# Restaging of the FFN weight loads and splits: one quarter of w1 per staging buffer in block 0, all of w2 through the hidden-ring buffer into block 1, and the start constants' views rehomed

A Trainium2 kernel in raw Bass, reviewed for correctness before it was run.

## The reference

~~~python
import numpy as np
import jax
import jax.numpy as jnp
def _softmax(x, axis=-1):
    return jax.nn.softmax(x, axis=axis)
def _gelu(x):
    return jax.nn.gelu(x, approximate=True)
def _silu(x):
    return jax.nn.silu(x)
def _sigmoid(x):
    return jax.nn.sigmoid(x)
def _layernorm(x, axis=-1, eps=1e-05):
    m = jnp.mean(x, axis=axis, keepdims=True)
    v = jnp.var(x, axis=axis, keepdims=True)
    return (x - m) / jnp.sqrt(v + eps)
def _scatter_add(tgt, idx, src, axis=0):
    return tgt.at[idx].add(src)
def _segment_sum(src, seg, n):
    return jax.ops.segment_sum(src, seg, n)
kernel_name = 'mk_adj_ffn_d1_adj_r2_b35186'
def setup_inputs(seed: int=0):
    np.random.seed(seed)
    _w = jnp.asarray
    def _rec_inputs():
        import jax
        import jax.numpy as jnp
        _gk = jax.random.key(seed)
        x = -8.776e-05 + 1 * jax.random.normal(jax.random.fold_in(_gk, 1), (10000, 128), jnp.float32)
        _w = (1.0 + jnp.arange(10000, dtype=jnp.float32)) ** (-0.5)
        _w = _w / _w.mean()
        _pij = jnp.clip(0.0002 * _w[:, None] * _w[None, :], 0.0, 1.0)
        _a = jax.random.uniform(jax.random.fold_in(_gk, 2), (10000, 10000)) < _pij
        _a = jnp.logical_or(_a, jnp.eye(10000, dtype=bool))
        _af = _a.astype(jnp.float32)
        _af = _af * jax.random.uniform(jax.random.fold_in(_gk, 3), (10000, 10000), jnp.float32, 0.05, 1)
        adj = _af
        return (x, adj)
    x, adj = _rec_inputs()
    def _L0_gnn_setup():
        import jax, jax.numpy as jnp
        import numpy as np
        N_USER = 10000
        N_ITEM = 10000
        HID = 128
        key = jax.random.key(seed)
        k1, k2, k3, k4, k5, k6, k7 = jax.random.split(key, 7)
        scale = 1.0 / np.sqrt(HID)
        return {'user_feat': jax.random.normal(k1, (N_USER, HID), dtype=jnp.float32), 'item_feat': jax.random.normal(k2, (N_ITEM, HID), dtype=jnp.float32), 'adj': jax.random.uniform(k3, (N_USER, N_ITEM), dtype=jnp.float32), 'W_item': jax.random.uniform(k4, (HID, HID), dtype=jnp.float32, minval=-scale, maxval=scale), 'b_item': jax.random.uniform(k5, (HID,), dtype=jnp.float32, minval=-scale, maxval=scale), 'W_user': jax.random.uniform(k6, (HID, HID), dtype=jnp.float32, minval=-scale, maxval=scale), 'b_user': jax.random.uniform(k7, (HID,), dtype=jnp.float32, minval=-scale, maxval=scale)}
    _L0_gnn_all = _L0_gnn_setup()
    _L0_gnn_in = {k: v for k, v in _L0_gnn_all.items() if k in ('item_feat', 'W_item', 'b_item', 'W_user', 'b_user')}
    del _L0_gnn_all
    def _L0_ffn_setup():
        import jax, jax.numpy as jnp
        import numpy as np
        D_MODEL = 128
        EXPERT_DIM = 256
        NUM_EXPERTS = 8
        TOP_K = 2
        SEQ_LEN = 1024
        BATCH = 2
        key = jax.random.key(seed)
        ks = jax.random.split(key, 8)
        s = 0.02
        x = jax.random.normal(ks[0], (SEQ_LEN, BATCH, D_MODEL), dtype=jnp.float32)
        Wg = jax.random.normal(ks[1], (D_MODEL, NUM_EXPERTS), dtype=jnp.float32) * s
        bg = jax.random.normal(ks[2], (NUM_EXPERTS,), dtype=jnp.float32) * s
        bias = jnp.zeros((NUM_EXPERTS,), dtype=jnp.float32)
        W1 = jax.random.normal(ks[3], (NUM_EXPERTS, D_MODEL, EXPERT_DIM), dtype=jnp.float32) * s
        b1 = jax.random.normal(ks[4], (NUM_EXPERTS, EXPERT_DIM), dtype=jnp.float32) * s
        W2 = jax.random.normal(ks[5], (NUM_EXPERTS, EXPERT_DIM, D_MODEL), dtype=jnp.float32) * s
        b2 = jax.random.normal(ks[6], (NUM_EXPERTS, D_MODEL), dtype=jnp.float32) * s
        return {'x': x, 'Wg': Wg, 'bg': bg, 'bias': bias, 'W1': W1, 'b1': b1, 'W2': W2, 'b2': b2}
    _L0_ffn_all = _L0_ffn_setup()
    _L0_ffn_in = {k: v for k, v in _L0_ffn_all.items() if k in ('Wg', 'bg', 'bias', 'W1', 'b1', 'W2', 'b2')}
    del _L0_ffn_all
    return {'x': x, 'adj': adj, 'L0_gnn_item_feat': _L0_gnn_in['item_feat'], 'L0_gnn_W_item': _L0_gnn_in['W_item'], 'L0_gnn_b_item': _L0_gnn_in['b_item'], 'L0_gnn_W_user': _L0_gnn_in['W_user'], 'L0_gnn_b_user': _L0_gnn_in['b_user'], 'L0_ffn_Wg': _L0_ffn_in['Wg'], 'L0_ffn_bg': _L0_ffn_in['bg'], 'L0_ffn_bias': _L0_ffn_in['bias'], 'L0_ffn_W1': _L0_ffn_in['W1'], 'L0_ffn_b1': _L0_ffn_in['b1'], 'L0_ffn_W2': _L0_ffn_in['W2'], 'L0_ffn_b2': _L0_ffn_in['b2']}
def reference(x, adj, L0_gnn_item_feat, L0_gnn_W_item, L0_gnn_b_item, L0_gnn_W_user, L0_gnn_b_user, L0_ffn_Wg, L0_ffn_bg, L0_ffn_bias, L0_ffn_W1, L0_ffn_b1, L0_ffn_W2, L0_ffn_b2):
    import jax
    import jax.numpy as jnp
    def _L0_gnn_ref(user_feat, item_feat, adj, W_item, b_item, W_user, b_user):
        import jax, jax.numpy as jnp
        import numpy as np
        N_USER = 10000
        N_ITEM = 10000
        HID = 128
        h = item_feat @ W_item.T + b_item
        b = user_feat @ W_user.T + b_user
        return jax.nn.relu(adj @ h + b)
    def _L0_ffn_ref(x, Wg, bg, bias, W1, b1, W2, b2):
        import jax, jax.numpy as jnp
        import numpy as np
        D_MODEL = 128
        EXPERT_DIM = 256
        NUM_EXPERTS = 8
        TOP_K = 2
        SEQ_LEN = 1024
        BATCH = 2
        x_flat = x.reshape(-1, D_MODEL)
        gate_logits = x_flat @ Wg + bg + bias
        topk_vals, topk_idx = jax.lax.top_k(gate_logits, TOP_K)
        topk_w = jax.nn.softmax(topk_vals, axis=-1)
        combine = (jax.nn.one_hot(topk_idx, NUM_EXPERTS, dtype=x.dtype) * topk_w[..., None]).sum(axis=1)
        h = jax.nn.relu(jnp.einsum('td,edh->teh', x_flat, W1) + b1)
        y = jnp.einsum('teh,ehd->ted', h, W2) + b2
        out = jnp.einsum('ted,te->td', y, combine)
        return out.reshape(x.shape)
    x = x + _L0_gnn_ref(_layernorm(x, axis=-1), L0_gnn_item_feat, adj, L0_gnn_W_item, L0_gnn_b_item, L0_gnn_W_user, L0_gnn_b_user)
    x = x + _L0_ffn_ref(_layernorm(x, axis=-1)[None], L0_ffn_Wg, L0_ffn_bg, L0_ffn_bias, L0_ffn_W1, L0_ffn_b1, L0_ffn_W2, L0_ffn_b2)[0]
    return x
_drawn_inputs = setup_inputs
def setup_inputs(seed=0):
    import zlib
    import numpy as np
    out = dict(_drawn_inputs(seed))
    spreads = {'L0_ffn_bias': (0.0, 0.319)}
    factors = {'L0_ffn_bg': 23.505, 'L0_ffn_b1': 23.149, 'L0_ffn_b2': 4.498}
    for name, (base, spread) in spreads.items():
        noise = np.random.default_rng([zlib.crc32(name.encode()), seed]).standard_normal(out[name].shape)
        drawn = base * np.exp(spread * noise) if base else spread * noise
        out[name] = jnp.asarray(drawn.astype(out[name].dtype))
    for name, factor in factors.items():
        out[name] = (out[name] * factor).astype(out[name].dtype)
    return out
~~~

## The kernel before

This version passed the check below.

Parts that the change does not touch are left out, as marked.

~~~python
from contextlib import ExitStack
import concourse.bass as bass
from concourse import mybir
F32 = mybir.dt.float32
F32R = mybir.dt.float32r
U32 = mybir.dt.uint32
ALU = mybir.AluOpType
ACT = mybir.ActivationFunctionType
P = 128
N = 10000
D = 128
E = 8
H = 256
HC = E * H // P
BLOCK = 512
FULL = N // BLOCK
LAST = N - FULL * BLOCK
BLOCKS = FULL + 1
Q = 4
assert LAST > 0 and BLOCK == Q * P and LAST % (2 * Q) == 0
TILES = -(-N // P)
CHUNKS = [2] * 39 + [1]
CH = len(CHUNKS)
FIRST = [sum(CHUNKS[:c]) for c in range(CH + 1)]
RING, LO_RING = 5, 4
AHEAD_HI, AHEAD_LO = 4, 3
assert sum(CHUNKS) == TILES and CH % RING == 0 and CH % LO_RING == 0
GROUPS = -(-TILES // 4)
HR = 4
SR = 3
ITEMS = HR - 1
H_AHEAD = 3
H_MADE = [4 * (g - H_AHEAD) + 2 for g in range(GROUPS)]
QUARTER = HC * P // 4
EPS = 1e-5
TAIL = N - (TILES - 1) * P
QUAD = 32
assert 0 < TAIL <= QUAD and P == 4 * QUAD
CR = 4 * E
TURN_X1, TURN_LN, GATE, TURN_C, TURN_X, USER = 5, 13, 20, 29, 60, 70
LAYER1 = [31 + 4 * k for k in range(HC)]
LATE = [50 + round(3.67 * k) for k in range(HC)]
TO_SPLIT, TO_LAYER2 = 5, 15
W_SPLIT = [c + i for c in (12, 22) for i in range(4)]
W_LOAD = [c - 7 for c in W_SPLIT]
LOAD_X, LOAD_XT = 13, 33
assert LAYER1[-1] - TILES < TURN_LN and LATE[-1] - TILES < TURN_C < LAYER1[0]
assert max(LAYER1[-1], LATE[-1]) + TO_LAYER2 < TILES + LAYER1[0] + TO_LAYER2
C_ID, C_WU, C_WG, C_B1, C_BU, C_IOTA, C_END = 0, 128, 256, 264, 280, 281, 313
S_WI, S_B2, S_B2_LOW, S_SIGN, S_BG, S_BIAS, S_END = 0, 128, 256, 384, 385, 417, 449
def chunk_of(slot):
    return next(c for c in range(CH) if slot < FIRST[c + 1])
def width(b):
    return LAST if isinstance(b, int) and b == BLOCKS - 1 else BLOCK
def layer1_slots(b, age):
    late = isinstance(b, int) and b - age == FULL - 1
    return [s - (age - 1) * TILES for s in (LATE if late else LAYER1)]
def result_chunk(b):
    return chunk_of(layer1_slots(b, 2)[-1] + TO_LAYER2)
def build(nc, adjT, adjT_last, itemT, x, x_last, xT, xT_last, w1, w2, consts, item_bias, selectors, start,
          outT, outT_last):
    with ExitStack() as ctx:
        def sb(name, shape, dt=F32):
            return ctx.enter_context(nc.sbuf_tensor(name, shape, dt))
        def ps(name):
            return ctx.enter_context(nc.psum_tensor(name, [P, BLOCK], F32))
        def sem(name):
            return ctx.enter_context(nc.semaphore(name))
        raw = sb("raw", [P, RING, max(CHUNKS) * BLOCK])
        adj_hi = sb("adj_hi", [P, RING, max(CHUNKS) * BLOCK], F32R)
        adj_lo = sb("adj_lo", [P, LO_RING, max(CHUNKS) * BLOCK], F32R)
        h_hi = sb("h_hi", [P, TILES, D], F32R)
        h_lo = sb("h_lo", [P, TILES, D], F32R)
        w1_hi = sb("w1_hi", [P, HC * P], F32R)
        w1_lo = sb("w1_lo", [P, HC * P], F32R)
        w2_hi = sb("w2_hi", [P, HC * P], F32R)
        w2_lo = sb("w2_lo", [P, HC * P], F32R)
        cst = sb("cst", [P, C_END])
        gate_bias = sb("gate_bias", [P, Q, E])
        wg_parts = sb("wg_parts", [P, 2, E], F32R)
        select = sb("select", [CR, E, P], F32R)
        b2_both = sb("b2_both", [CR, D], F32R)
        rows = sb("rows", [P, Q, D])
        cols = sb("cols", [P, BLOCK])
        xT_sb = sb("xT_sb", [P, BLOCK])
        x1T = sb("x1T", [P, BLOCK])
        x1T_old = sb("x1T_old", [P, BLOCK])
        out_sb = sb("out_sb", [P, BLOCK])
        w_raw = [x1T_old, out_sb, x1T, cols]
        ln_hi = sb("ln_hi", [P, BLOCK], F32R)
        ln_lo = sb("ln_lo", [P, BLOCK], F32R)
        pre = sb("pre", [P, 2, BLOCK])
        hid_sb = sb("hid_sb", [P, HR, BLOCK])
        hid_hi = sb("hid_hi", [P, SR, BLOCK], F32R)
        hid_lo = sb("hid_lo", [P, SR, BLOCK], F32R)
        stats = sb("stats", [P, 2, Q, 6])
        moments = sb("moments", [P, 2, Q, 2])
        var_eps = sb("var_eps", [P, 2, Q])
        rstd = sb("rstd", [P, 2, Q])
        shift = sb("shift", [P, 2, Q])
        spacer = sb("spacer", [1, 1])
        minus_half = sb("minus_half", [P, Q])
        logits = sb("logits", [P, Q, E])
        top = sb("top", [P, Q, 8])
        top_at = sb("top_at", [P, Q, 8], U32)
        top_f = sb("top_f", [P, Q, 2])
        gap = sb("gap", [P, Q])
        egap = sb("egap", [P, Q])
        den = sb("den", [P, Q])
        wt = sb("wt", [P, 2, Q])
        hot = sb("hot", [P, 2, Q, E])
        comb = sb("comb", [P, Q, E])
        comb_hi = sb("comb_hi", [P, Q, E], F32R)
        comb_two = sb("comb_two", [P, Q, 2, 2 * E])
        combT = sb("combT", [CR, BLOCK], F32R)
        ident = cst[:, C_ID:C_ID + P]
        wuT = cst[:, C_WU:C_WU + D]
        wg = cst[:, C_WG:C_WG + E]
        b1 = cst[:, C_B1:C_B1 + HC]
        b_user = cst[:, C_BU:C_BU + 1]
        iota = cst[:, C_IOTA:C_IOTA + Q * E].rearrange("p (q e) -> p q e", q=Q)
        wiT = xT_sb[:, S_WI:S_WI + D]
        b2_raw = xT_sb[0:CR, S_B2:S_B2 + D]
        b2_low = xT_sb[0:CR, S_B2_LOW:S_B2_LOW + D]
        b2_sign = xT_sb[0:CR, S_SIGN:S_SIGN + 1]
        bg = xT_sb[:, S_BG:S_BG + Q * E].rearrange("p (q e) -> p q e", q=Q)
        bias = xT_sb[:, S_BIAS:S_BIAS + Q * E].rearrange("p (q e) -> p q e", q=Q)
        item_bc = hid_sb[:, ITEMS, :]
        acc = ps("acc")
        y = ps("y")
        hid = [ps(f"hid{i}") for i in range(2)]
        wgt = [ps(f"wgt{i}") for i in range(2)]
        turn_a = ps("turn_a")
        turn_b = ps("turn_b")
        start_loaded = sem("start_loaded")
        bias_loaded = sem("bias_loaded")
        const_loaded = sem("const_loaded")
        select_loaded = sem("select_loaded")
        item_loaded = [sem(f"item_loaded{i}") for i in range(ITEMS)]
        w_loaded = [sem(f"w_loaded{i}") for i in range(4)]
        select_made = sem("select_made")
        small_made = sem("small_made")
        half_made = sem("half_made")
        h_made = sem("h_made")
        h_full = sem("h_full")
        h_hi_made = sem("h_hi_made")
        h_lo_made = sem("h_lo_made")
        h_last_made = sem("h_last_made")
        w_hi_made = sem("w_hi_made")
        w_lo_made = sem("w_lo_made")
        raw_loaded = [sem(f"raw_loaded{i}") for i in range(RING)]
        hi_ready = sem("hi_ready")
        lo_ready = sem("lo_ready")
        chunk_used = sem("chunk_used")
        acc_read = sem("acc_read")
# ... lines 156 to 190 left out
        ROUTER_STEPS = 12
        SMALL = 5
        def upto(b, age, per, i):
            return b * per + (i + 1 - age * per)
        def ln_parts(b, age):
            if isinstance(b, int) and b - age == BLOCKS - 1:
                return adj_hi[:, 0, 0:BLOCK], adj_lo[:, 0, 0:BLOCK]
            return ln_hi[:, :], ln_lo[:, :]
        def sum_bank(b, age):
            return acc if isinstance(b, int) and b - age == BLOCKS - 1 else y
        def before(b, age, k, ring):
            if k >= ring:
                return upto(b, age, HC, k - ring)
            if isinstance(b, int) and b == age:
                return None
            return upto(b, age, HC, max(j for j in range(HC) if j % ring == k) - HC)
        def quarter(i):
            return slice(i % 4 * QUARTER, (i % 4 + 1) * QUARTER)
        block = ctx.enter_context(nc.Block())
        @block.sync
        def _(sp):
            def of(full, last, b):
                if isinstance(b, int) and b == BLOCKS - 1:
                    return last
                return full[bass.ds(b, 1)].rearrange("a p n -> (a p) n")
            def load_items(g):
                if g >= ITEMS:
                    sp.wait_ge(h_made, g - ITEMS + 1)
                n = min(4, TILES - 4 * g) * P
                sp.dma_start(hid_sb[:, g % ITEMS, 0:n], itemT[:, 4 * g * P:4 * g * P + n])\
                  .then_inc(item_loaded[g % ITEMS], 16)
            def load_adj(b, c):
                w = width(b)
                sp.dma_start(raw[:, c % RING, 0:CHUNKS[c] * w],
                             of(adjT, adjT_last, b)[:, FIRST[c] * w:FIRST[c + 1] * w])\
                  .then_inc(raw_loaded[c % RING], 16)
            def load_x(b):
                w = width(b)
                if not (isinstance(b, int) and b == 0):
                    sp.wait_ge(ln_turned, b)
                sp.dma_start(rows[0:w // Q, :, :].rearrange("p q d -> p (q d)"), of(x, x_last, b))\
                  .then_inc(x_loaded, 16)
            def load_xT(b):
                w = width(b)
                if isinstance(b, int) and b == 0:
                    sp.wait_ge(h_full, GROUPS)
                    sp.wait_ge(small_made, SMALL)
                else:
                    sp.wait_ge(x1_ready, b)
                sp.dma_start(xT_sb[:, 0:w], of(xT, xT_last, b)).then_inc(xT_loaded, 16)
            def store(b, age):
                w = width(b - age)
                sp.wait_ge(out_ready, b - (age - 1))
                sp.dma_start(of(outT, outT_last, b - age), out_sb[:, 0:w]).then_inc(out_stored, 16)
            def iteration(b, adj, next_adj, old):
                for c in range(CH):
                    if c + RING < CH and adj:
                        sp.wait_ge(lo_ready, upto(b, 0, CH, c))
                        load_adj(b, c + RING)
                    elif c + RING >= CH and next_adj:
                        sp.wait_ge(lo_ready, upto(b, 0, CH, c))
                        load_adj(b + 1, c + RING - CH)
                    if adj and c == LOAD_X:
                        load_x(b)
                    if adj and c == LOAD_XT:
                        load_xT(b)
                    if old and c == result_chunk(b) + 3:
                        store(b, 2)
                    if isinstance(b, int) and b == 0:
                        for g in range(ITEMS + H_AHEAD, GROUPS):
                            if c == chunk_of(H_MADE[g - ITEMS]):
                                load_items(g)
                        if c in W_LOAD:
                            i = W_LOAD.index(c)
                            if i == 0:
                                sp.wait_ge(select_made, 2)
                            if i >= 4:
                                sp.wait_ge(w_lo_made, i - 3)
                            sp.dma_start(w_raw[i % 4][:, :], (w1, w2)[i // 4][:, quarter(i)])\
                              .then_inc(w_loaded[i % 4], 16)
            sp.dma_start(xT_sb[:, 0:S_END], start).then_inc(start_loaded, 16)
            load_items(0)
            sp.dma_start(item_bc, item_bias).then_inc(bias_loaded, 16)
            load_adj(0, 0)
            load_items(1)
            load_items(2)
            sp.dma_start(cst[:, :], consts).then_inc(const_loaded, 16)
            for i in range(2):
                sp.dma_start(w_raw[i][0:CR, :], selectors[:, i * BLOCK:(i + 1) * BLOCK]).then_inc(select_loaded, 16)
            for c in range(1, RING):
                load_adj(0, c)
                if c <= H_AHEAD:
                    load_items(ITEMS - 1 + c)
            iteration(0, True, True, False)
            iteration(1, True, True, False)
            with sp.Fori(2, BLOCKS - 2) as b:
                iteration(b, True, True, True)
            iteration(BLOCKS - 2, True, True, True)
            iteration(BLOCKS - 1, True, False, True)
            store(BLOCKS, 2)
            store(BLOCKS + 1, 2)
            sp.wait_ge(out_stored, 16 * BLOCKS)
        @block.tensor
        def _(pe):
            def product(out, hi, lo, m_hi, m_lo, start, stop):
                pe.matmul(out, hi, m_hi, start=start, stop=False)
                pe.matmul(out, hi, m_lo, start=False, stop=False)
                return pe.matmul(out, lo, m_hi, start=False, stop=stop)
            def make_h(g):
                if g == 0:
                    pe.wait_ge(start_loaded, 16)
                if g >= 2:
                    pe.wait_ge(h_full, g - 1)
                pe.wait_ge(item_loaded[g % ITEMS], 16 * (g // ITEMS + 1))
                for t in range(min(4, TILES - 4 * g)):
                    mm = pe.matmul(hid[g % 2][:, t * D:(t + 1) * D], hid_sb[:, g % ITEMS, t * P:(t + 1) * P], wiT,
                                   start=True, stop=True)
                mm.then_inc(h_made, 1)
            def turn(out, source, rows_in, done):
                for q in range(Q):
                    mm = pe.transpose(out(q), source(q), ident[0:rows_in, 0:rows_in])
                mm.then_inc(done, 1)
            def adj_tile(b, t):
                w = width(b)
                c = chunk_of(t)
                i = t - FIRST[c]
                if isinstance(b, int) and b == 0 and t % 4 == 0:
                    pe.wait_ge(h_hi_made, t // 4 + 1)
                    pe.wait_ge(h_lo_made, t // 4 + 1)
                if isinstance(b, int) and b == 0 and t == TILES - 1:
                    pe.wait_ge(h_last_made, 1)
                if i == 0:
                    pe.wait_ge(hi_ready, upto(b, 0, CH, c))
                    pe.wait_ge(lo_ready, upto(b, 0, CH, c))
                at = slice(i * w, (i + 1) * w)
                if t < TILES - 1:
                    mm = product(acc[:, 0:w], h_hi[:, t, :], h_lo[:, t, :],
# ... lines 328 to 342 left out
            def layer1(b, age, k):
                w = width(b - age)
                if k == 0:
                    pe.wait_ge(w_lo_made, 8)
                if before(b, age, k, 2) is not None:
                    pe.wait_ge(pre_ready, before(b, age, k, 2))
                at = slice(k * P, (k + 1) * P)
                ln = ln_parts(b, age)
                product(hid[k % 2][:, 0:w], w1_hi[:, at], w1_lo[:, at], ln[0][:, 0:w], ln[1][:, 0:w],
                        start=True, stop=True).then_inc(hid_done, 1)
            def spread_weights(b, age, e):
# ... lines 354 to 360 left out
            def layer2(b, age, k):
                w = width(b - age)
                total = sum_bank(b, age)[:, 0:w]
                if k == 0:
                    if not (isinstance(b, int) and b in (1, BLOCKS)):
                        pe.wait_ge(out_ready, upto(b, 2, 1, 0))
                    pe.matmul(total, b2_both[:, :], combT[:, 0:w], start=True, stop=False)
                pe.wait_ge(hid_lo_made, upto(b, age, HC, k))
                at = slice(k * P, (k + 1) * P)
                product(total, w2_hi[:, at], w2_lo[:, at], hid_hi[:, k % SR, 0:w], hid_lo[:, k % SR, 0:w],
                        start=False, stop=(k == HC - 1)).then_inc(hid_used, 1)
            def iteration(b, adj, prev, old):
                w = width(b)
                u = width(b - 1) // Q
                for s in range(TILES):
                    if isinstance(b, int) and b == 0 and s in H_MADE:
                        make_h(H_MADE.index(s))
                    if prev and s == TURN_X1:
                        pe.wait_ge(x1_ready, upto(b, 1, 1, 0))
                        turn(lambda q: turn_a[0:u, q * D:(q + 1) * D],
                             lambda q: x1T[:, q * u:(q + 1) * u], P, x1_turned)
                    if prev and s == TURN_LN:
                        pe.wait_ge(x1_normed, upto(b, 1, 1, 0))
# ... lines 384 to 386 left out
                    if prev and s == TURN_C:
                        pe.wait_ge(comb_ready, upto(b, 1, 1, 0))
                        turn(lambda q: turn_b[0:CR, q * u:(q + 1) * u],
                             lambda q: comb_two[0:u, q, :, :].rearrange("p r e -> p (r e)"), u, comb_turned)
                    for age in (1, 2):
                        for k, slot in enumerate(layer1_slots(b, age)):
                            if (prev, old)[age - 1] and slot == s:
                                layer1(b, age, k)
# ... lines 395 to 402 left out
                    if adj and s == USER:
                        pe.wait_ge(xcols_ready, upto(b, 0, 1, 0))
                        pe.matmul(acc[:, 0:w], wuT, cols[:, 0:w], start=False, stop=False)
                    if adj:
                        if s == 0 and prev:
# ... lines 408 to 412 left out
            iteration(0, True, False, False)
            pe.wait_ge(small_made, SMALL)
            pe.wait_ge(select_made, 2)
            iteration(1, True, True, False)
            with pe.Fori(2, BLOCKS - 1) as b:
# ... lines 418 to 422 left out
        def _(act):
            def copy(out, in_):
                return act.activation(out, in_, ACT.Copy)
            def hi(b, c):
                act.wait_ge(raw_loaded[c % RING], b * (16 * CH // RING) + 16 * (c // RING + 1))
                if not (isinstance(b, int) and b == 0 and c < RING):
                    act.wait_ge(chunk_used, b * CH + (c - RING + 1))
                n = CHUNKS[c] * width(b)
                copy(adj_hi[:, c % RING, 0:n], raw[:, c % RING, 0:n]).then_inc(hi_ready, 1)
            def h_hi_part(g):
                n = min(4, TILES - 4 * g)
                act.wait_ge(h_full, g + 1)
                copy(h_hi[:, 4 * g:4 * g + n, :].rearrange("p t d -> p (t d)"),
                     pre[:, g % 2, 0:n * D]).then_inc(h_hi_made, 1)
            def normalise(source, i, u, done):
                for q in range(Q):
                    last = act.activation(rows[0:u, q, :], source(q), ACT.Identity,
                                          bias=shift[0:u, i, q:q + 1], scale=rstd[0:u, i, q:q + 1])
                last.then_inc(done, 1)
            def relu_hidden(b, age, k):
                w = width(b - age)
                act.wait_ge(hid_done, upto(b, age, HC, k))
                if before(b, age, k, 2) is not None:
                    act.wait_ge(hid_ready, before(b, age, k, 2))
                act.activation(pre[:, k % 2, 0:w], hid[k % 2][:, 0:w], ACT.Relu,
                               bias=b1[:, k:k + 1]).then_inc(pre_ready, 1)
            def split_hidden(b, age, k):
                w = width(b - age)
                act.wait_ge(hid_ready, upto(b, age, HC, k))
                if before(b, age, k, SR) is not None:
                    act.wait_ge(hid_used, before(b, age, k, SR))
                copy(hid_hi[:, k % SR, 0:w], hid_sb[:, k % HR, 0:w]).then_inc(hid_hi_made, 1)
            def iteration(b, adj, next_adj, prev, old):
                w = width(b)
                wp = width(b - 1)
                for c in range(CH):
                    if isinstance(b, int) and b == 0:
                        for g in range(H_AHEAD, GROUPS):
                            if c == chunk_of(H_MADE[g]):
                                h_hi_part(g)
                    if adj and c + AHEAD_HI < CH:
                        hi(b, c + AHEAD_HI)
                    elif next_adj and c + AHEAD_HI >= CH:
                        hi(b + 1, c + AHEAD_HI - CH)
                    if isinstance(b, int) and b == 0:
                        if c in W_SPLIT:
                            i = W_SPLIT.index(c)
                            act.wait_ge(w_loaded[i % 4], 16 * (i // 4 + 1))
                            copy((w1_hi, w2_hi)[i // 4][:, quarter(i)], w_raw[i % 4][:, :]).then_inc(w_hi_made, 1)
                    if prev and c == chunk_of(TURN_LN) - 1:
                        act.wait_ge(x1_shift, upto(b, 1, 1, 0))
                        normalise(lambda q: turn_a[0:wp // Q, q * D:(q + 1) * D], 0, wp // Q, x1_normed)
                    if prev and c == chunk_of(TURN_LN):
                        act.wait_ge(ln_turned, upto(b, 1, 1, 0))
                        copy(ln_parts(b, 1)[0][:, 0:wp], turn_b[:, 0:wp]).then_inc(ln_hi_made, 1)
                        copy(cols[:, 0:wp], turn_b[:, 0:wp]).then_inc(ln_cols, 1)
                    if prev and c == chunk_of(GATE) + 2:
                        act.wait_ge(gap_ready, upto(b, 1, 1, 0))
                        act.activation(egap[:, :], gap[:, :], ACT.Exp).then_inc(egap_ready, 1)
                    if prev and c == chunk_of(TURN_C):
                        act.wait_ge(comb_turned, upto(b, 1, 1, 0))
                        copy(combT[:, 0:wp], turn_b[0:CR, 0:wp]).then_inc(combT_ready, 1)
                    for age in (1, 2):
                        for k, slot in enumerate(layer1_slots(b, age)):
                            if (prev, old)[age - 1] and FIRST[c] <= slot < FIRST[c + 1]:
                                relu_hidden(b, age, k)
                            if (prev, old)[age - 1] and FIRST[c] <= slot + TO_SPLIT < FIRST[c + 1]:
                                split_hidden(b, age, k)
                    if adj and c == chunk_of(TURN_X) - 3:
                        act.wait_ge(x_shift, upto(b, 0, 1, 0))
                        normalise(lambda q: rows[0:w // Q, q, :], 1, w // Q, x_normed)
                    if adj and c == chunk_of(TURN_X):
                        act.wait_ge(x_turned, upto(b, 0, 1, 0))
                        copy(cols[:, 0:w], turn_a[:, 0:w]).then_inc(xcols_ready, 1)
                if adj:
                    act.wait_ge(chunk_used, upto(b, 0, CH, CH - 1))
                    act.activation(cols[:, 0:w], acc[:, 0:w], ACT.Relu, bias=b_user).then_inc(acc_read, 1)
            hi(0, 0)
            for g in range(H_AHEAD):
                h_hi_part(g)
            for c in range(1, AHEAD_HI):
                hi(0, c)
            for i in range(2):
                act.wait_ge(select_loaded, 32)
                copy(select[:, i * E // 2:(i + 1) * E // 2, :].rearrange("p e m -> p (e m)"),
                     w_raw[i][0:CR, :]).then_inc(select_made, 1)
            act.wait_ge(start_loaded, 16)
            copy(b2_both[:, :], b2_raw).then_inc(small_made, 1)
            act.wait_ge(const_loaded, 16)
            copy(wg_parts[:, 0, :], wg).then_inc(small_made, 1)
            iteration(0, True, True, False, False)
            iteration(1, True, True, True, False)
            with act.Fori(2, BLOCKS - 2) as b:
                iteration(b, True, True, True, True)
            iteration(BLOCKS - 2, True, True, True, True)
            iteration(BLOCKS - 1, True, False, True, True)
            iteration(BLOCKS, False, False, True, True)
            iteration(BLOCKS + 1, False, False, False, True)
        @block.gpsimd
        def _(pool):
            def root(i, steps, count, rooted):
                pool.wait_ge(steps, count)
                pool.tensor_tensor(rstd[:, i, :], var_eps[:, i, :], minus_half[:, :], ALU.pow).then_inc(rooted, 1)
            def split_hidden(b, age, k):
                w = width(b - age)
                pool.wait_ge(hid_hi_made, upto(b, age, HC, k))
                pool.tensor_tensor(hid_lo[:, k % SR, 0:w], hid_sb[:, k % HR, 0:w], hid_hi[:, k % SR, 0:w],
                                   ALU.subtract).then_inc(hid_lo_made, 1)
            def h_lo_part(g):
                n = min(4, TILES - 1 - 4 * g)
                pool.wait_ge(h_hi_made, g + 1)
                pool.tensor_tensor(h_lo[:, 4 * g:4 * g + n, :].rearrange("p t d -> p (t d)"),
                                   pre[:, g % 2, 0:n * D],
                                   h_hi[:, 4 * g:4 * g + n, :].rearrange("p t d -> p (t d)"),
                                   ALU.subtract).then_inc(h_lo_made, 1)
            def w_lo_part(i):
                pool.wait_ge(w_hi_made, i + 1)
                pool.tensor_tensor((w1_lo, w2_lo)[i // 4][:, quarter(i)], w_raw[i % 4][:, :],
                                   (w1_hi, w2_hi)[i // 4][:, quarter(i)], ALU.subtract).then_inc(w_lo_made, 1)
            def iteration(b, adj, prev, old):
                for s in range(TILES):
                    if isinstance(b, int) and b == 0:
                        if s in H_MADE:
                            h_lo_part(H_MADE.index(s))
                        if s in FIRST and FIRST.index(s) in W_SPLIT:
                            w_lo_part(W_SPLIT.index(FIRST.index(s)))
                    if prev and s == TURN_X1:
                        root(0, x1_stats, upto(b, 1, 3, 2), x1_rstd)
                    for age in (1, 2):
                        for k, slot in enumerate(layer1_slots(b, age)):
                            if (prev, old)[age - 1] and slot + TO_SPLIT == s:
                                split_hidden(b, age, k)
                    if adj and s == TURN_X - 10:
                        root(1, x_stats, upto(b, 0, 3, 2), x_rstd)
            pool.memset(minus_half[:, :], -0.5).then_inc(half_made, 1)
            pool.wait_ge(half_made, 1)
            for g in range(H_AHEAD):
                h_lo_part(g)
            iteration(0, True, False, False)
            iteration(1, True, True, False)
            with pool.Fori(2, BLOCKS - 1) as b:
                iteration(b, True, True, True)
            iteration(BLOCKS - 1, True, True, True)
# ... lines 566 to 568 left out
        def _(dve):
            def lo(b, c):
                dve.wait_ge(hi_ready, upto(b, 0, CH, c))
                if not (isinstance(b, int) and b == 0 and c < LO_RING):
                    dve.wait_ge(chunk_used, b * CH + (c - LO_RING + 1))
                w = width(b)
                n = (CHUNKS[c] - (c == CH - 1)) * w
                if n > 0:
                    last = dve.tensor_tensor(adj_lo[:, c % LO_RING, 0:n], raw[:, c % RING, 0:n],
                                             adj_hi[:, c % RING, 0:n], ALU.subtract)
                if c == CH - 1:
                    low = slice(2 * QUAD, P)
                    last = dve.tensor_tensor(adj_hi[low, c % RING, n:n + w], raw[low, c % RING, n:n + w],
                                             adj_hi[low, c % RING, n:n + w], ALU.subtract)
                last.then_inc(lo_ready, 1)
            def h_with_bias(g):
# ... lines 585 to 590 left out
                dve.tensor_tensor(pre[:, g % 2, 0:n], hid[g % 2][:, 0:n], item_bc[:, 0:n], ALU.add)\
                   .then_inc(h_full, 1)
            def h_last_tile():
                g = GROUPS - 1
                at = TILES - 1 - 4 * g
                dve.wait_ge(h_hi_made, GROUPS)
                for low in (slice(QUAD, 2 * QUAD), slice(3 * QUAD, P)):
                    last = dve.tensor_tensor(h_hi[low, TILES - 1, :], pre[low, g % 2, at * D:(at + 1) * D],
                                             h_hi[low, TILES - 1, :], ALU.subtract)
                last.then_inc(h_last_made, 1)
            def carry_wait():
                dve.memset(spacer[:, :], 0.0)
            def moments_of(source, i, u, b, age, steps):
                for q in range(Q):
                    last = dve.bn_stats(stats[0:u, i, q, :], source(q))
                last.then_inc(steps, 1)
                dve.wait_ge(steps, upto(b, age, 3, 0))
# ... lines 608 to 617 left out
            def wide(v):
                return v.broadcast_to([P, Q, E])
            def twice(v):
                return v.unsqueeze(2).broadcast_to([P, Q, 2, E])
            def router_steps(b, age, step):
                def then(instruction):
# ... lines 624 to 626 left out
                    dve.wait_ge(router, upto(b, age, ROUTER_STEPS, step - 1))
                return then
            def route_top(b, age):
                then = router_steps(b, age, 0)
# ... lines 631 to 638 left out
                then(last)
                dve.tensor_tensor(gap[:, :], top[:, :, 1], top[:, :, 0], ALU.subtract).then_inc(gap_ready, 1)
                for q in range(Q):
                    last = dve.max_index(top_at[:, q, :], top[:, q, :], logits[:, q, :])
# ... lines 643 to 647 left out
            def route_weights(b, age):
# ... lines 649 to 661 left out
                dve.tensor_tensor(comb_two[:, :, :, E:2 * E], twice(comb[:, :, :]), hi,
                                  ALU.subtract).then_inc(comb_ready, 1)
            def weigh(b, age, k):
                w = width(b - age)
# ... lines 666 to 668 left out
                if before(b, age, k, HR) is not None:
                    dve.wait_ge(hid_lo_made, before(b, age, k, HR))
                dve.tensor_tensor(hid_sb[:, k % HR, 0:w], pre[:, k % 2, 0:w], wgt[k // 2 % 2][:, 0:w],
                                  ALU.mult).then_inc(hid_ready, 1)
            def result(b, age):
                w = width(b - age)
                dve.wait_ge(hid_used, upto(b, age, HC, HC - 1))
                dve.wait_ge(old_ready, upto(b, age, 1, 0))
                if not (isinstance(b, int) and b == age):
                    dve.wait_ge(out_stored, upto(b, age + 1, 16, 15))
                dve.tensor_tensor(out_sb[:, 0:w], sum_bank(b, age)[:, 0:w], x1T_old[:, 0:w], ALU.add).then_inc(out_ready, 1)
            def keep_x1(b, age):
                w = width(b - age)
                if not (isinstance(b, int) and b == age):
                    dve.wait_ge(out_ready, upto(b, age + 1, 1, 0))
                dve.wait_ge(x1_ready, upto(b, age, 1, 0))
                dve.tensor_copy(x1T_old[:, 0:w], x1T[:, 0:w]).then_inc(old_ready, 1)
            def iteration(b, adj, next_adj, prev, old):
                w = width(b)
                u = width(b - 1) // Q
                for c in range(CH):
                    if isinstance(b, int) and b == 0:
                        for g in range(H_AHEAD, GROUPS):
                            if c == chunk_of(H_MADE[g]):
                                h_with_bias(g)
                    if adj and c + AHEAD_LO < CH:
                        lo(b, c + AHEAD_LO)
                    elif next_adj and c + AHEAD_LO >= CH:
                        lo(b + 1, c + AHEAD_LO - CH)
                    if isinstance(b, int) and b == 0 and c == chunk_of(H_MADE[-1]):
                        h_last_tile()
                    if prev and c == chunk_of(TURN_X1):
# ... lines 701 to 726 left out
                if adj:
# ... lines 728 to 730 left out
                    dve.wait_ge(xT_loaded, upto(b, 0, 16, 15))
                    dve.tensor_tensor(x1T[:, 0:w], cols[:, 0:w], xT_sb[:, 0:w], ALU.add).then_inc(x1_ready, 1)
            dve.memset(var_eps[:, :, :], 1.0)
            dve.memset(logits[:, :, :], 0.0)
# ... lines 735 to 740 left out
            dve.wait_ge(start_loaded, 16)
            dve.tensor_tensor(gate_bias[:, :, :], bg, bias, ALU.add).then_inc(small_made, 1)
            dve.wait_ge(small_made, 3)
            dve.scalar_tensor_tensor(out=b2_both[:, :], in0=b2_both[:, :], scalar=b2_sign, in1=b2_low,
                                     op0=ALU.mult, op1=ALU.add).then_inc(small_made, 1)
            dve.tensor_tensor(wg_parts[:, 1, :], wg, wg_parts[:, 0, :], ALU.subtract).then_inc(small_made, 1)
            iteration(0, True, True, False, False)
            iteration(1, True, True, True, False)
# ... lines 749 to 755 left out
def kernel(**inputs):
# ... lines 757 to 784 left out
    consts[:, C_IOTA:C_IOTA + Q * E] = np.tile(np.arange(E, dtype=f32), Q)
# ... lines 786 to 792 left out
    start[:, S_BG:S_BG + Q * E] = np.tile(a["L0_ffn_bg"], Q)
    start[:, S_BIAS:S_BIAS + Q * E] = np.tile(a["L0_ffn_bias"], Q)
# ... lines 795 to 797 left out
    arrays = {
# ... lines 799 to 808 left out
        "item_bias": np.tile(a["L0_gnn_b_item"], (P, 4)),
# ... lines 810 to 814 left out
    for name, array in arrays.items():
        feed[name + "_dram"] = np.ascontiguousarray(array)
        args.append(nc.dram_tensor(name + "_dram", array.shape, F32, kind="ExternalInput").ap())
    for name, shape in (("outT_dram", (FULL, D, BLOCK)), ("outT_last_dram", (D, LAST))):
        args.append(nc.dram_tensor(name, shape, F32, kind="ExternalOutput").ap())
# ... lines 820 to 825 left out
~~~

## The change

The change spreads preparation of the split FFN weights more evenly. The four quarters of w1 each get their own staging buffer late in block 0. w2 comes in with a single DMA into `hid_sb`, which is idle once the item products are done, and is split at the start of block 1 before the first layer-1 product. The start constants move to `x1T`, which frees `xT_sb` to stage a w1 quarter and lets the first `xT` load wait only for `w_lo_made`.

~~~diff
--- before.py
+++ after.py
@@ -40,10 +40,10 @@
 TURN_X1, TURN_LN, GATE, TURN_C, TURN_X, USER = 5, 13, 20, 29, 60, 70
 LAYER1 = [31 + 4 * k for k in range(HC)]
 LATE = [50 + round(3.67 * k) for k in range(HC)]
 TO_SPLIT, TO_LAYER2 = 5, 15
-W_SPLIT = [c + i for c in (12, 22) for i in range(4)]
-W_LOAD = [c - 7 for c in W_SPLIT]
+W1_LOAD, W1_SPLIT, W2_SPLIT = (17, 19, 21, 23), (24, 26, 28, 29), (1, 3, 5, 7)
+LOAD_W2 = 39
 LOAD_X, LOAD_XT = 13, 33
 assert LAYER1[-1] - TILES < TURN_LN and LATE[-1] - TILES < TURN_C < LAYER1[0]
 assert max(LAYER1[-1], LATE[-1]) + TO_LAYER2 < TILES + LAYER1[0] + TO_LAYER2
 C_ID, C_WU, C_WG, C_B1, C_BU, C_IOTA, C_END = 0, 128, 256, 264, 280, 281, 313
@@ -85,9 +85,9 @@
         xT_sb = sb("xT_sb", [P, BLOCK])
         x1T = sb("x1T", [P, BLOCK])
         x1T_old = sb("x1T_old", [P, BLOCK])
         out_sb = sb("out_sb", [P, BLOCK])
-        w_raw = [x1T_old, out_sb, x1T, cols]
+        w1_raw = [x1T_old, out_sb, xT_sb, cols]
         ln_hi = sb("ln_hi", [P, BLOCK], F32R)
         ln_lo = sb("ln_lo", [P, BLOCK], F32R)
         pre = sb("pre", [P, 2, BLOCK])
         hid_sb = sb("hid_sb", [P, HR, BLOCK])
@@ -118,14 +118,14 @@
         wg = cst[:, C_WG:C_WG + E]
         b1 = cst[:, C_B1:C_B1 + HC]
         b_user = cst[:, C_BU:C_BU + 1]
         iota = cst[:, C_IOTA:C_IOTA + Q * E].rearrange("p (q e) -> p q e", q=Q)
-        wiT = xT_sb[:, S_WI:S_WI + D]
-        b2_raw = xT_sb[0:CR, S_B2:S_B2 + D]
-        b2_low = xT_sb[0:CR, S_B2_LOW:S_B2_LOW + D]
-        b2_sign = xT_sb[0:CR, S_SIGN:S_SIGN + 1]
-        bg = xT_sb[:, S_BG:S_BG + Q * E].rearrange("p (q e) -> p q e", q=Q)
-        bias = xT_sb[:, S_BIAS:S_BIAS + Q * E].rearrange("p (q e) -> p q e", q=Q)
+        wiT = x1T[:, S_WI:S_WI + D]
+        b2_raw = x1T[0:CR, S_B2:S_B2 + D]
+        b2_low = x1T[0:CR, S_B2_LOW:S_B2_LOW + D]
+        b2_sign = x1T[0:CR, S_SIGN:S_SIGN + 1]
+        bg = x1T[:, S_BG:S_BG + Q * E].rearrange("p (q e) -> p q e", q=Q)
+        bias = x1T[:, S_BIAS:S_BIAS + Q * E].rearrange("p (q e) -> p q e", q=Q)
         item_bc = hid_sb[:, ITEMS, :]
         acc = ps("acc")
         y = ps("y")
         hid = [ps(f"hid{i}") for i in range(2)]
@@ -136,9 +136,10 @@
         bias_loaded = sem("bias_loaded")
         const_loaded = sem("const_loaded")
         select_loaded = sem("select_loaded")
         item_loaded = [sem(f"item_loaded{i}") for i in range(ITEMS)]
-        w_loaded = [sem(f"w_loaded{i}") for i in range(4)]
+        w1_loaded = [sem(f"w1_loaded{i}") for i in range(4)]
+        w2_loaded = sem("w2_loaded")
         select_made = sem("select_made")
         small_made = sem("small_made")
         half_made = sem("half_made")
         h_made = sem("h_made")
@@ -204,9 +205,9 @@
             if isinstance(b, int) and b == age:
                 return None
             return upto(b, age, HC, max(j for j in range(HC) if j % ring == k) - HC)
         def quarter(i):
-            return slice(i % 4 * QUARTER, (i % 4 + 1) * QUARTER)
+            return slice(i * QUARTER, (i + 1) * QUARTER)
         block = ctx.enter_context(nc.Block())
         @block.sync
         def _(sp):
             def of(full, last, b):
@@ -232,10 +233,9 @@
                   .then_inc(x_loaded, 16)
             def load_xT(b):
                 w = width(b)
                 if isinstance(b, int) and b == 0:
-                    sp.wait_ge(h_full, GROUPS)
-                    sp.wait_ge(small_made, SMALL)
+                    sp.wait_ge(w_lo_made, 4)
                 else:
                     sp.wait_ge(x1_ready, b)
                 sp.dma_start(xT_sb[:, 0:w], of(xT, xT_last, b)).then_inc(xT_loaded, 16)
             def store(b, age):
@@ -259,25 +259,25 @@
                     if isinstance(b, int) and b == 0:
                         for g in range(ITEMS + H_AHEAD, GROUPS):
                             if c == chunk_of(H_MADE[g - ITEMS]):
                                 load_items(g)
-                        if c in W_LOAD:
-                            i = W_LOAD.index(c)
+                        if c in W1_LOAD:
+                            i = W1_LOAD.index(c)
                             if i == 0:
                                 sp.wait_ge(select_made, 2)
-                            if i >= 4:
-                                sp.wait_ge(w_lo_made, i - 3)
-                            sp.dma_start(w_raw[i % 4][:, :], (w1, w2)[i // 4][:, quarter(i)])\
-                              .then_inc(w_loaded[i % 4], 16)
+                            sp.dma_start(w1_raw[i][:, :], w1[:, quarter(i)]).then_inc(w1_loaded[i], 16)
+                        if c == LOAD_W2:
+                            sp.wait_ge(h_full, GROUPS)
+                            sp.dma_start(hid_sb[:, :, :].rearrange("p r n -> p (r n)"), w2).then_inc(w2_loaded, 16)
             sp.dma_start(xT_sb[:, 0:S_END], start).then_inc(start_loaded, 16)
             load_items(0)
             sp.dma_start(item_bc, item_bias).then_inc(bias_loaded, 16)
             load_adj(0, 0)
             load_items(1)
             load_items(2)
             sp.dma_start(cst[:, :], consts).then_inc(const_loaded, 16)
             for i in range(2):
-                sp.dma_start(w_raw[i][0:CR, :], selectors[:, i * BLOCK:(i + 1) * BLOCK]).then_inc(select_loaded, 16)
+                sp.dma_start(w1_raw[i][0:CR, :], selectors[:, i * BLOCK:(i + 1) * BLOCK]).then_inc(select_loaded, 16)
             for c in range(1, RING):
                 load_adj(0, c)
                 if c <= H_AHEAD:
                     load_items(ITEMS - 1 + c)
@@ -463,13 +463,16 @@
                     if adj and c + AHEAD_HI < CH:
                         hi(b, c + AHEAD_HI)
                     elif next_adj and c + AHEAD_HI >= CH:
                         hi(b + 1, c + AHEAD_HI - CH)
-                    if isinstance(b, int) and b == 0:
-                        if c in W_SPLIT:
-                            i = W_SPLIT.index(c)
-                            act.wait_ge(w_loaded[i % 4], 16 * (i // 4 + 1))
-                            copy((w1_hi, w2_hi)[i // 4][:, quarter(i)], w_raw[i % 4][:, :]).then_inc(w_hi_made, 1)
+                    if isinstance(b, int) and b == 0 and c in W1_SPLIT:
+                        i = W1_SPLIT.index(c)
+                        act.wait_ge(w1_loaded[i], 16)
+                        copy(w1_hi[:, quarter(i)], w1_raw[i][:, :]).then_inc(w_hi_made, 1)
+                    if isinstance(b, int) and b == 1 and c in W2_SPLIT:
+                        i = W2_SPLIT.index(c)
+                        act.wait_ge(w2_loaded, 16)
+                        copy(w2_hi[:, quarter(i)], hid_sb[:, i, :]).then_inc(w_hi_made, 1)
                     if prev and c == chunk_of(TURN_LN) - 1:
                         act.wait_ge(x1_shift, upto(b, 1, 1, 0))
                         normalise(lambda q: turn_a[0:wp // Q, q * D:(q + 1) * D], 0, wp // Q, x1_normed)
                     if prev and c == chunk_of(TURN_LN):
@@ -504,9 +507,9 @@
                 hi(0, c)
             for i in range(2):
                 act.wait_ge(select_loaded, 32)
                 copy(select[:, i * E // 2:(i + 1) * E // 2, :].rearrange("p e m -> p (e m)"),
-                     w_raw[i][0:CR, :]).then_inc(select_made, 1)
+                     w1_raw[i][0:CR, :]).then_inc(select_made, 1)
             act.wait_ge(start_loaded, 16)
             copy(b2_both[:, :], b2_raw).then_inc(small_made, 1)
             act.wait_ge(const_loaded, 16)
             copy(wg_parts[:, 0, :], wg).then_inc(small_made, 1)
@@ -534,19 +537,24 @@
                 pool.tensor_tensor(h_lo[:, 4 * g:4 * g + n, :].rearrange("p t d -> p (t d)"),
                                    pre[:, g % 2, 0:n * D],
                                    h_hi[:, 4 * g:4 * g + n, :].rearrange("p t d -> p (t d)"),
                                    ALU.subtract).then_inc(h_lo_made, 1)
-            def w_lo_part(i):
-                pool.wait_ge(w_hi_made, i + 1)
-                pool.tensor_tensor((w1_lo, w2_lo)[i // 4][:, quarter(i)], w_raw[i % 4][:, :],
-                                   (w1_hi, w2_hi)[i // 4][:, quarter(i)], ALU.subtract).then_inc(w_lo_made, 1)
+            def w_lo_part(made, part_hi, part_lo, source, i):
+                pool.wait_ge(w_hi_made, made)
+                pool.tensor_tensor(part_lo[:, quarter(i)], source, part_hi[:, quarter(i)],
+                                   ALU.subtract).then_inc(w_lo_made, 1)
             def iteration(b, adj, prev, old):
                 for s in range(TILES):
                     if isinstance(b, int) and b == 0:
                         if s in H_MADE:
                             h_lo_part(H_MADE.index(s))
-                        if s in FIRST and FIRST.index(s) in W_SPLIT:
-                            w_lo_part(W_SPLIT.index(FIRST.index(s)))
+                        for i, c in enumerate(W1_SPLIT):
+                            if s == FIRST[c]:
+                                w_lo_part(i + 1, w1_hi, w1_lo, w1_raw[i][:, :], i)
+                    if isinstance(b, int) and b == 1:
+                        for i, c in enumerate(W2_SPLIT):
+                            if s == FIRST[c]:
+                                w_lo_part(i + 5, w2_hi, w2_lo, hid_sb[:, i, :], i)
                     if prev and s == TURN_X1:
                         root(0, x1_stats, upto(b, 1, 3, 2), x1_rstd)
                     for age in (1, 2):
                         for k, slot in enumerate(layer1_slots(b, age)):
~~~

## The check

The check is the build for the chip, then a run in the instruction-level simulator with its race detector on. The run must end, and the outputs must be finite and agree with the reference within bounds. The ways it can end:

A. it passes
B. a data race: two accesses to the same memory (SBUF, PSUM or DRAM) that nothing orders, a PSUM bank conflict among them
C. a semaphore race: a wait that different increments can meet, or an increment or clear that is not ordered with a wait and can change what the wait sees
D. deadlock or hang: instructions wait on each other for ever, whether the build finds the cycle, the simulator stops, or the run times out
E. NaN or inf turns up in an output or on the way
F. wrong values: finite, but they differ from the reference by more than the check allows
G. a read of memory that was never written or still holds another tile's data, or an access out of bounds
H. the build refuses the kernel: no space, an operand or instruction that the hardware rules do not allow, or a check of the builder such as low-precision accumulation
I. the chip stops the program with an error

## The review, before the run

**Start constants (highest risk).** Every view of the start block now points into `x1T`: `wiT = x1T[:, S_WI:S_WI + D]`, `b2_raw`, `b2_low`, `b2_sign`, `bg`, `bias`. The load in the sync engine's prologue is an unchanged context line: `sp.dma_start(xT_sb[:, 0:S_END], start).then_inc(start_loaded, 16)`. The data therefore lands in `xT_sb`, while all readers look in `x1T`.

Nothing else shown fills `x1T` in time.
- The old w load through `w_raw[2]` is gone, because `w1_raw = [x1T_old, out_sb, xT_sb, cols]` no longer contains `x1T`.
- The remaining write shown is the DVE add `x1T = cols + xT_sb` at the end of iteration 0.
- The omitted prologue lines belong to the old version, which had no reason to clear `x1T`.

`make_h(0)` waits for `start_loaded` at 16. The wait is satisfied, but by a transfer to another buffer. The first matmul then takes `wiT`, 128 columns of never-written `x1T`, as its moving operand.

The simulator holds NaN there. Every `h` tile, then `acc` and every output column would be NaN. `gate_bias` and `b2_both` read the same unwritten bytes. No semaphore can repair this, and it happens near the very start of the run.

**`cols` as the fourth staging buffer (second doubt).** Pool reads `w1_raw[3]`, which is `cols`, at chunk 29, slot 58. ACT overwrites `cols` at chunk 30 with `copy(cols[:, 0:w], turn_a[:, 0:w])` after `x_turned`.
- That chain reaches back to Pool only through `root(1, ...)` at slot 50, so it covers nothing Pool does at slot 58.
- PE has waited for `h_lo_made` 15 by tile 56, which is Pool slot 46.
- `load_xT`'s wait for `w_lo_made` 4 protects `xT_sb`, not `cols`.
- Before the change the last staging read was at slot 50, ahead of `root` in Pool's order, and so it was covered.

From the visible lines this read and write look unordered. It comes far later than the first bad read.

**Other staging buffers.**
- `x1T_old` and `out_sb` are reloaded after `select_made` 2, so the selector copies are finished. Their next DVE writers come in blocks 1 and 2.
- `xT_sb` is overwritten by the w1 load at chunk 21. The start DMA is ordered before it through `start_loaded`, `h_made` and `load_items`. `load_xT(0)` then waits for `w_lo_made` 4, after Pool's third read.

**w2 through `hid_sb`.**
- Shapes agree: 4 × 512 = 2048 = HC × P columns, and `QUARTER` = 512.
- The DMA waits for `h_full` = GROUPS, which covers PE's item reads (through `h_made`) and DVE's `item_bc` reads.
- In block 1 `weigh` has no `hid_lo_made` wait for k < 4. However, `layer1` with k = 0 waits for `w_lo_made` 8, and `hid_done` and `pre_ready` carry that order on to DVE. This is safe.

**Counts.**
- `w_hi_made` rises 4 in block 0 and 4 in block 1. Pool waits for 1..4 and then 5..8 (`i + 5`).
- `w_lo_made` reaches 8, as PE expects.
- Each `w1_loaded[i]` gets one 16, and `w2_loaded` gets one 16 that is waited on four times.
- No increment is ambiguous.

**Deadlock.** SP at chunk 33 waits for Pool slot 58. That needs ACT chunk 29, which needs raw chunk 33, already issued at SP chunk 28. ACT chunk 1 of block 1 needs SP chunk 39 of block 0, which does not depend on it. No cycle found.

**Build.** No new operand forms, PSUM use or SBUF space are introduced. The number of semaphores grows by one.

The place that deserves the least trust is the pairing of the start DMA's destination with the views on `x1T`. The failure is a read of unwritten SBUF. Whether it is reported as that read or as the NaN it yields is the main uncertainty.

A 1%, B 10%, C 1%, D 1%, E 31%, F 2%, G 52%, H 1%, I 1%.

Forecast: G

## The result

The version read memory that it had not written, or went out of bounds.

~~~text
RuntimeError: Attempt to read data for sbuf tensor x1T (id: 23) accessed memory that's uninitialized
~~~

## The repair

A later version passed the same check. Against the failing version:

~~~diff
--- before.py
+++ after.py
@@ -262,19 +262,19 @@
                                 load_items(g)
                         if c in W1_LOAD:
                             i = W1_LOAD.index(c)
                             if i == 0:
                                 sp.wait_ge(select_made, 2)
                             sp.dma_start(w1_raw[i][:, :], w1[:, quarter(i)]).then_inc(w1_loaded[i], 16)
                         if c == LOAD_W2:
                             sp.wait_ge(h_full, GROUPS)
                             sp.dma_start(hid_sb[:, :, :].rearrange("p r n -> p (r n)"), w2).then_inc(w2_loaded, 16)
-            sp.dma_start(xT_sb[:, 0:S_END], start).then_inc(start_loaded, 16)
+            sp.dma_start(x1T[:, 0:S_END], start).then_inc(start_loaded, 16)
             load_items(0)
             sp.dma_start(item_bc, item_bias).then_inc(bias_loaded, 16)
             load_adj(0, 0)
             load_items(1)
             load_items(2)
             sp.dma_start(cst[:, :], consts).then_inc(const_loaded, 16)
             for i in range(2):
                 sp.dma_start(w1_raw[i][0:CR, :], selectors[:, i * BLOCK:(i + 1) * BLOCK]).then_inc(select_loaded, 16)
             for c in range(1, RING):
@@ -490,18 +490,20 @@
                             if (prev, old)[age - 1] and FIRST[c] <= slot < FIRST[c + 1]:
                                 relu_hidden(b, age, k)
                             if (prev, old)[age - 1] and FIRST[c] <= slot + TO_SPLIT < FIRST[c + 1]:
                                 split_hidden(b, age, k)
                     if adj and c == chunk_of(TURN_X) - 3:
                         act.wait_ge(x_shift, upto(b, 0, 1, 0))
                         normalise(lambda q: rows[0:w // Q, q, :], 1, w // Q, x_normed)
                     if adj and c == chunk_of(TURN_X):
                         act.wait_ge(x_turned, upto(b, 0, 1, 0))
+                        if isinstance(b, int) and b == 0:
+                            act.wait_ge(w_lo_made, 4)
                         copy(cols[:, 0:w], turn_a[:, 0:w]).then_inc(xcols_ready, 1)
                 if adj:
                     act.wait_ge(chunk_used, upto(b, 0, CH, CH - 1))
                     act.activation(cols[:, 0:w], acc[:, 0:w], ACT.Relu, bias=b_user).then_inc(acc_read, 1)
             hi(0, 0)
             for g in range(H_AHEAD):
                 h_hi_part(g)
             for c in range(1, AHEAD_HI):
                 hi(0, c)
~~~

## Which parts matter

Each of these was run through the same check:

- only the part of the repair at lines 271 to 271 (from `sp.dma_start(xT_sb[:, 0:S_END], start).then_inc(start_loaded, 16)`) of the failing version: failed with a data race ("RaceCondition: Single-core race (core 0) / WRITE(cols) without proper synchronization with prior op READ(cols) which is Activation instruction #64, but this WRITE is only synchronized with Activation instructions through #59. / Prior Instruction I-3212 : ACT Activation wait:S[w1_loaded3]>=16 out=[dt.float32r@w1_hi_set+1536:[[2048, 128], [1, 512]]] in=[dt.float32@cols_set:[[512, 128], [1, 512]], 0, 1, 0] func=ActivationFunctionType.Copy  update:S[w_hi_made]++1")
- only the part of the repair at lines 499 to 499 (from `copy(cols[:, 0:w], turn_a[:, 0:w]).then_inc(xcols_ready, 1)`) of the failing version: read memory that it had not written, or went out of bounds, as before

## Why

**The fault.** The change moves the views of the start block from `xT_sb` to `x1T`, for example `wiT = x1T[:, S_WI:S_WI + D]`, together with `b2_raw`, `b2_low`, `b2_sign`, `bg` and `bias`. The load that should fill them was left as it was: `sp.dma_start(xT_sb[:, 0:S_END], start).then_inc(start_loaded, 16)`. The constants land in `xT_sb`, and every reader looks in `x1T`.

Nothing shown writes `x1T` before those readers. Its old use as a staging buffer ended with `w1_raw = [x1T_old, out_sb, xT_sb, cols]`. Its remaining visible writer is the DVE add into `x1T` at the end of each iteration that runs with `adj`.

**How the message comes about.** `make_h(0)` executes `pe.wait_ge(start_loaded, 16)`. The DMA meets that wait, but it vouches for a different buffer. The following matmul takes `wiT` as an operand, and the simulator refuses the read: "sbuf tensor x1T (id: 23) accessed memory that's uninitialized".

The message does not name the reader. PE's matmul is the likely one: ACT reaches `copy(b2_both[:, :], b2_raw)` only after three calls of `h_hi_part`, which wait for `h_full`. Part of DVE's prologue is left out.

**What the repair does.** It has two independent parts.

The first redirects the DMA to `x1T[:, 0:S_END]`. This is the cure for the reported failure. With it alone, the uninitialised read is gone and a data race appears. With only the other part, the uninitialised read stays as before.

The second part adds, in block 0, `act.wait_ge(w_lo_made, 4)` before `copy(cols[:, 0:w], turn_a[:, 0:w])`. It has nothing to do with the uninitialised read. It removes a second fault that the first had hidden: `cols` is also `w1_raw[3]`, split at chunk 29, and it is overwritten at chunk 30.

**The race in numbers.** The tool says that the write is synchronised with Activation instructions only "through #59", while the read is #64. Counting ACT's activations from 1:
- The prologue issues 11: four early `hi`, three `h_hi_part`, two selector copies, one `b2_both` copy and one `wg_parts` copy.
- Chunks 0 to 23 of block 0 add 36 (one `hi` per chunk, plus an `h_hi_part` on each odd chunk), which reaches #47.
- Chunks 24, 25 and 26 add two each, which reaches #53.
- Chunk 27 adds `h_hi_part`, `hi` and four normalisations, #56 to #59. The last one raises `x_normed`.
- Chunk 28 gives #60 and #61. Chunk 29 gives #62, #63 and the fourth w1 split, #64.

The wait on `x_turned` before the chunk-30 copy reaches back through `x_normed` to #59 and no further. Both instructions are on ACT, and the checker does not accept program order alone.

In the version before, the last staging split was at chunk 25, ahead of that normalisation, so the same chain covered it. The new `W1_SPLIT` moved it past.

`w_lo_made` reaches 4 only after Pool's fourth subtraction, which itself waited for `w_hi_made` 4. The added wait therefore orders both ACT's read and Pool's read of `cols` before the overwrite. It adds real ordering and does not merely silence the check.

**Not settled.** No run shows which instruction made the refused read. No run shows whether the checker would have reported Pool's read of `cols` separately. The race message does not print the writer; the count above and the place of the repair point to ACT's chunk-30 copy.

## On a chip

The first fault would do harm on a chip: by the code alone, `W_item`, the two gate biases and the `b2` parts are never in `x1T`, so `h` and the router would be computed from whatever bytes lie there, and the outputs would be wrong. For the second fault, Pool's read of `cols` against ACT's overwrite is a cross-engine access with no semaphore between them, which the Trainium skill's "Trainium Architecture — The Big Picture" calls a real hazard. Whether ACT's own read followed by its own later write would go wrong is not shown.

## The review in hindsight

The review was right, and the deciding step was comparing the destination of an unchanged line with the redirected views: "The data therefore lands in `xT_sb`, while all readers look in `x1T`." It then noted that the `start_loaded` wait is met "by a transfer to another buffer", and that no remaining write fills `x1T` in time. It left open whether the report would be of the read or of a NaN; the simulator refused the read.

Its second doubt was also borne out once the first fault was repaired, but for a different reader. It wrote "Pool reads `w1_raw[3]`, which is `cols`, at chunk 29" and followed the chain only back to Pool. The tool named ACT's own split copy of `cols` at that chunk. The review did not ask whether that read was ordered with ACT's chunk-30 copy by anything beyond program order. The same chain shows it: `x_normed` is raised at chunk 27, before the split at chunk 29.

## What to carry to other kernels

When a buffer's views are moved to another tensor, list every writer of the old tensor as well as the readers. An unchanged load line is one place where the move gets lost, and its semaphore can still be satisfied. When a staging read is moved later in the schedule, recheck which semaphore covered its reuse, on the same engine too: here a chain that ended at `x_normed` covered chunk 25 but not chunk 29. After curing the first failure, expect that it may have hidden another one.
